# A change to a kernel

A Trainium2 kernel in raw Bass. Each change is traced through the code before it is run; then its result is given, and at the end why.

## The inputs

The reference program's inputs, by name, type and shape:

~~~text
r_dense_features: float32 [2048, 128]
ids: int32 [2048, 26]
tbl_0: float32 [12500, 128]
tbl_1: float32 [125000, 128]
tbl_2: float32 [1000, 128]
tbl_3: float32 [12500, 128]
tbl_4: float32 [1000, 128]
tbl_5: float32 [12500, 128]
tbl_6: float32 [1000, 128]
tbl_7: float32 [1000, 128]
tbl_8: float32 [1000, 128]
tbl_9: float32 [1250, 128]
tbl_10: float32 [1000, 128]
tbl_11: float32 [1250, 128]
tbl_12: float32 [12500, 128]
tbl_13: float32 [1250, 128]
tbl_14: float32 [1000, 128]
tbl_15: float32 [12500, 128]
tbl_16: float32 [1000, 128]
tbl_17: float32 [1250, 128]
tbl_18: float32 [1000, 128]
tbl_19: float32 [12500, 128]
tbl_20: float32 [12500, 128]
tbl_21: float32 [1000, 128]
tbl_22: float32 [12500, 128]
tbl_23: float32 [12500, 128]
tbl_24: float32 [1000, 128]
tbl_25: float32 [1000, 128]
W_top1: float32 [607, 512]
b_top1: float32 [512]
W_top2: float32 [512, 256]
b_top2: float32 [256]
W_top3: float32 [256, 1]
~~~

## The kernel

This version passes the check below.

~~~python
from contextlib import ExitStack
import numpy as np
import concourse.bass as bass
from concourse import mybir
ALU = mybir.AluOpType
ACT = mybir.ActivationFunctionType
F32 = mybir.dt.float32
F32R = mybir.dt.float32r
I32 = mybir.dt.int32
P = 128
FEATURES = 26
VECTORS = FEATURES + 1
SLOT = 32
QUAD = P // SLOT
GROUPS = 4
JJ = -(-VECTORS // GROUPS)
SUBS = 2
TILE = SUBS * P
BATCHES = 4
BQ = P // QUAD // BATCHES
UPPER1, UPPER2 = 512, 256
M1, M2 = UPPER1 // P, UPPER2 // P
LOOKED_UP = [2, 4, 6, 7, 8, 10]
GATHERED = [f for f in range(FEATURES) if f not in LOOKED_UP]
ORDER = LOOKED_UP + GATHERED + [FEATURES]
NL, NG = len(LOOKED_UP), len(GATHERED)
CHUNKS = 8
HALVES = 2
HC = CHUNKS // HALVES
LB = NL // 2
GB = -(-(NG + 1) // 4)
BLOCKS = LB + SUBS * GB
ACT_SAMPLES, DVE_SAMPLES = (0, 1, 2), (3,)
FREE = 1
BANKS = 2
def bank_of(block):
    return block % 2
def blocks_in(bank, blocks=BLOCKS):
    return (blocks - bank + 1) // 2
def gathered_vectors(g):
    return range(4 * g, min(4 * g + 4, NG + 1))
STEPS = M1 + M2 + 1
def build_dlrm_tower(nc, ids, looked_ids, dense, tables, small_tables, w1_pairs, w1_dense, b1, w2, b2, w3, eye,
                     row_numbers, out):
    tiles = dense.shape[0] // TILE
    ctx = ExitStack()
    with ctx:
        def sb(name, shape, dt):
            return ctx.enter_context(nc.sbuf_tensor(name, shape, dt))
        def psum(name, shape):
            return ctx.enter_context(nc.psum_tensor(name, shape, F32))
        def sem(name):
            return ctx.enter_context(nc.semaphore(name))
        w1_raw = sb("w1_raw", [P, JJ, UPPER1], F32)
        w1_hi = sb("w1_hi", [P, JJ, UPPER1], F32R)
        w1_lo = sb("w1_lo", [P, JJ, UPPER1], F32R)
        wd_sum = sb("wd_sum", [P, UPPER1], F32)
        wd_hi = sb("wd_hi", [P, UPPER1], F32R)
        wd_lo = sb("wd_lo", [P, UPPER1], F32R)
        w2_hi = sb("w2_hi", [P, M1, UPPER2], F32R)
        w2_lo = sb("w2_lo", [P, M1, UPPER2], F32R)
        w3_sb = sb("w3_sb", [P, M2], F32)
        b1_sb = sb("b1_sb", [P, M1], F32)
        b2_sb = sb("b2_sb", [P, M2], F32)
        eye_sb = sb("eye_sb", [P, P], F32)
        rown_sb = sb("rown_sb", [P, CHUNKS], F32)
        table_hi = sb("table_hi", [P, NL, CHUNKS, P], F32R)
        table_lo = sb("table_lo", [P, NL, CHUNKS, P], F32R)
        idx = [sb(f"idx{u}", [P, FEATURES], I32) for u in range(SUBS)]
        spread = sb("spread", [P, NL, TILE], I32)
        onehot = sb("onehot", [P, CHUNKS, TILE], F32R)
        rows = [sb(f"rows{u}", [P, NG + 1, P], F32) for u in range(SUBS)]
        vectors = sb("vectors", [P, TILE, SLOT], F32)
        x_hi = sb("x_hi", [P, TILE], F32R)
        x_lo = sb("x_lo", [P, TILE], F32R)
        pairs = sb("pairs", [P, JJ, P], F32)
        pairs_hi = sb("pairs_hi", [P, JJ, TILE], F32R)
        pairs_lo = sb("pairs_lo", [P, JJ, TILE], F32R)
        r1 = sb("r1", [P, M1, TILE], F32)
        r1_hi = sb("r1_hi", [P, M1, TILE], F32R)
        r1_lo = sb("r1_lo", [P, M1, TILE], F32R)
        r2 = sb("r2", [P, M2, TILE], F32)
        y = sb("y", [1, TILE], F32)
        stage = vectors[:].rearrange("p s v -> p (s v)")
        table_raw = stage[:, 0:NL * CHUNKS * P].rearrange("p (f c d) -> p f c d", f=NL, c=CHUNKS)
        at = NL * CHUNKS * P
        wd_raw = stage[:, at:at + 2 * UPPER1].rearrange("p (c n) -> p c n", c=2)
        w2_raw = stage[:, at + 2 * UPPER1:at + 2 * UPPER1 + M1 * UPPER2].rearrange("p (k n) -> p k n", k=M1)
        ps_v = [psum(f"ps_v{b}", [P, 512]) for b in range(2)]
        ps_g = [psum(f"ps_g{b}", [P, BQ, P]) for b in range(2)]
        ps_h = [psum(f"ps_h{b}", [P, 512]) for b in range(2)]
        constants_in = sem("constants_in")
        tables_in = sem("tables_in")
        small_weights_in = sem("small_weights_in")
        w1_in = sem("w1_in")
        rounded = sem("rounded")
        summed = sem("summed")
        tables_split = sem("tables_split")
        weights_split = sem("weights_split")
        stage_read = sem("stage_read")
        pads_zeroed = sem("pads_zeroed")
        idx_in = [sem(f"idx_in{u}") for u in range(SUBS)]
        dense_in = [sem(f"dense_in{u}") for u in range(SUBS)]
        rows_in = [sem(f"rows_in{u}") for u in range(SUBS)]
        rows_used = [sem(f"rows_used{u}") for u in range(SUBS)]
        gathering = sem("gathering")
        spread_in = sem("spread_in")
        onehot_made = sem("onehot_made")
        onehot_used = sem("onehot_used")
        turned = [sem(f"turned{b}") for b in range(2)]
        vectors_out = [sem(f"vectors_out{b}") for b in range(2)]
        x_hi_out = sem("x_hi_out")
        products = [sem(f"products{b}") for b in range(2)]
        act_moved = sem("act_moved")
        dve_moved = sem("dve_moved")
        pairs_hi_out = sem("pairs_hi_out")
        pairs_split = sem("pairs_split")
        layer = [sem(f"layer{b}") for b in range(2)]
        layer_read = [sem(f"layer_read{b}") for b in range(2)]
        r1_split = sem("r1_split")
        stored = sem("stored")
        y_sent = sem("y_sent")
        block = ctx.enter_context(nc.Block())
        @block.sync
        def _(sp):
            def load_spread(t):
                sp.dma_start(spread[:], looked_ids[:, bass.ds(t * TILE, TILE)].partition_broadcast(P)
                             ).then_inc(spread_in, 16)
            def load_idx(t, u):
                sp.dma_start(idx[u][:], ids[bass.ds(t * TILE + u * P, P), :]).then_inc(idx_in[u], 16)
            def load_dense(t, u):
                sp.dma_start(rows[u][:, NG, :], dense[bass.ds(t * TILE + u * P, P), :]
                             ).then_inc(dense_in[u], 16)
            def store(t):
                bank = (STEPS - 1) % 2
                sp.wait_ge(layer_read[bank], t * blocks_in(bank, STEPS) + (blocks_in(bank, STEPS) + FREE))
                sp.dma_start(out[bass.ds(t * TILE, TILE), :].rearrange("b o -> o b"), y[:]).then_inc(stored, 16)
                sp.wait_ge(stored, t * 16 + 16)
                sp.sem_inc(y_sent, 1)
            sp.sem_inc(y_sent, FREE)
            for u in range(SUBS):
                load_idx(0, u)
            load_spread(0)
            sp.dma_start(rown_sb[:], row_numbers).then_inc(constants_in, 16)
            sp.dma_start(eye_sb[:], eye).then_inc(constants_in, 16)
            for u in range(SUBS):
                load_dense(0, u)
            with sp.Fori(0, tiles - 1) as t:
                sp.wait_ge(onehot_made, t * (NL * HALVES) + NL * HALVES)
                load_spread(t + 1)
                for u in range(SUBS):
                    sp.wait_ge(rows_in[u], t * (16 * NG) + 16 * NG)
                    load_idx(t + 1, u)
                    sp.wait_ge(rows_used[u], t + (1 + FREE))
                    load_dense(t + 1, u)
                store(t)
            store(tiles - 1)
        @block.gpsimd
        def _(pool):
            with pool.Fori(0, tiles) as t:
                for u in range(SUBS):
                    pool.wait_ge(idx_in[u], t * 16 + 16)
                    pool.wait_ge(rows_used[u], t + FREE)
                    pool.sem_inc(gathering, 1)
                    for n, f in enumerate(GATHERED):
                        nc.gpsimd.indirect_dma_start(
                            rows[u][:, n, :], None, tables[f],
                            bass.IndirectOffsetOnAxis(ap=idx[u][:, f:f + 1], axis=0),
                        ).then_inc(rows_in[u], 16)
        @block.tensor
        def _(pe):
            def bank_free(t, b):
                bank = bank_of(b)
                pe.wait_ge(vectors_out[bank], t * blocks_in(bank) + (blocks_in(bank, b) + FREE))
            def look_up(t, l):
                b = l // 2
                if l % 2 == 0:
                    bank_free(t, b)
                to = ps_v[bank_of(b)][:, (l % 2) * TILE:(l % 2 + 1) * TILE]
                for c in range(CHUNKS):
                    if c % HC == 0:
                        pe.wait_ge(onehot_made, t * (NL * HALVES) + (l * HALVES + c // HC + 1))
                    nc.tensor.matmul(to, table_hi[:, l, c, :], onehot[:, c, :], start=c == 0, stop=False)
                    last = nc.tensor.matmul(to, table_lo[:, l, c, :], onehot[:, c, :],
                                            start=False, stop=c == CHUNKS - 1)
                    if c % HC == HC - 1:
                        last.then_inc(turned[bank_of(b)] if l % 2 and c == CHUNKS - 1 else onehot_used, 1)
            def turn(t, u):
                pe.wait_ge(rows_in[u], t * (16 * NG) + 16 * NG)
                pe.wait_ge(dense_in[u], t * 16 + 16)
                for g in range(GB):
                    b = LB + u * GB + g
                    bank_free(t, b)
                    for n, v in enumerate(gathered_vectors(g)):
                        last = nc.tensor.transpose(ps_v[bank_of(b)][:, n * P:(n + 1) * P],
                                                   rows[u][:, v, :], eye_sb[:])
                    last.then_inc(turned[bank_of(b)], 1)
            def multiply_pairs(t, u):
                for bank in range(2):
                    pe.wait_ge(vectors_out[bank],
                               t * blocks_in(bank) + (blocks_in(bank, LB + (u + 1) * GB) + FREE))
                for k in range(BATCHES):
                    before = t * (SUBS * BATCHES) + (u * BATCHES + k - 1 + BANKS)
                    pe.wait_ge(act_moved, before)
                    pe.wait_ge(dve_moved, before)
                    for q in range(BQ):
                        s = u * P + (k * BQ + q) * QUAD
                        last = nc.tensor.matmul(
                            ps_g[k % 2][:, q, 0:QUAD * VECTORS],
                            vectors[:, s:s + QUAD, :].rearrange("p s v -> p (s v)"),
                            vectors[:, s:s + QUAD, 0:VECTORS], start=True, stop=True)
                    last.then_inc(products[k % 2], 1)
            def tower_step(t, step, terms, m=P):
                bank = step % 2
                pe.wait_ge(layer_read[bank], t * blocks_in(bank, STEPS) + (step // 2 + FREE))
                for n, (stationary, moving) in enumerate(terms):
                    last = nc.tensor.matmul(ps_h[bank][0:m, 0:TILE], stationary, moving,
                                            start=n == 0, stop=n == len(terms) - 1)
                last.then_inc(layer[bank], 1)
            def three(w_hi, w_lo, a_hi, a_lo):
                return [(w_hi, a_hi), (w_lo, a_hi), (w_hi, a_lo)]
            def layer1(t):
                pe.wait_ge(pairs_split, t * SUBS + (SUBS + FREE))
                for m in range(M1):
                    c = slice(m * P, m * P + P)
                    terms = three(wd_hi[:, c], wd_lo[:, c], x_hi[:], x_lo[:])
                    for k in range(JJ):
                        terms += three(w1_hi[:, k, c], w1_lo[:, k, c], pairs_hi[:, k, :], pairs_lo[:, k, :])
                    tower_step(t, m, terms)
            def layer2(t):
                pe.wait_ge(r1_split, t * M1 + M1)
                for m in range(M2):
                    c = slice(m * P, m * P + P)
                    terms = []
                    for k in range(M1):
                        terms += three(w2_hi[:, k, c], w2_lo[:, k, c], r1_hi[:, k, :], r1_lo[:, k, :])
                    tower_step(t, M1 + m, terms)
            def layer3(t):
                for step in range(M1, M1 + M2):
                    pe.wait_ge(layer_read[step % 2], t * blocks_in(step % 2, STEPS) + (step // 2 + 1 + FREE))
                tower_step(t, M1 + M2, [(w3_sb[:, m:m + 1], r2[:, m, :]) for m in range(M2)], m=1)
            def subtiles(t):
                for u in range(SUBS):
                    turn(t, u)
                    multiply_pairs(t, u)
            pe.wait_ge(constants_in, 16 * 2)
            pe.wait_ge(tables_split, 1)
            pe.wait_ge(pads_zeroed, 1)
            for l in range(NL):
                look_up(0, l)
            pe.wait_ge(weights_split, 1)
            with pe.Fori(0, tiles - 1) as t:
                subtiles(t)
                for l in range(0, NL - 2):
                    look_up(t + 1, l)
                layer1(t)
                look_up(t + 1, NL - 2)
                layer2(t)
                look_up(t + 1, NL - 1)
                layer3(t)
            subtiles(tiles - 1)
            layer1(tiles - 1)
            layer2(tiles - 1)
            layer3(tiles - 1)
        def block_places(b):
            bank = ps_v[bank_of(b)]
            if b < LB:
                return (bank[:].rearrange("p (v s) -> p v s", v=2),
                        vectors[:, :, 2 * b:2 * b + 2].rearrange("p s v -> p v s"))
            u, g = divmod(b - LB, GB)
            n, first = len(gathered_vectors(g)), NL + 4 * g
            return (bank[:, 0:n * P].rearrange("p (v s) -> p v s", v=n),
                    vectors[:, u * P:(u + 1) * P, first:first + n].rearrange("p s v -> p v s"))
        def share(k, s, g):
            n = len(range(g, VECTORS, GROUPS))
            frm = ps_g[k % 2][SLOT * s:SLOT * s + SLOT, :, s * VECTORS + g:(s + 1) * VECTORS:GROUPS]
            first = k * BQ * QUAD + s
            to = pairs[SLOT * g:SLOT * g + SLOT, 0:n, first:first + (BQ - 1) * QUAD + 1:QUAD]
            return to, frm.rearrange("p q j -> p j q")
        @block.scalar
        def _(act):
            def blocks_out(t, some):
                for b in some:
                    if bank_of(b) == 0:
                        act.wait_ge(turned[0], t * blocks_in(0) + (blocks_in(0, b) + 1))
                        frm, to = block_places(b)
                        nc.scalar.copy(to, frm).then_inc(vectors_out[0], 1)
            def subtile(t, u):
                blocks_out(t, range(LB + u * GB, LB + (u + 1) * GB))
                b = LB + (u + 1) * GB - 1
                act.wait_ge(vectors_out[bank_of(b)], t * blocks_in(bank_of(b)) + (blocks_in(bank_of(b), b) + 1 + FREE))
                nc.scalar.copy(x_hi[:, u * P:(u + 1) * P], vectors[:, u * P:(u + 1) * P, VECTORS - 1]
                               ).then_inc(x_hi_out, 1)
                act.sem_inc(rows_used[u], 1)
                act.wait_ge(pairs_split, t * SUBS + (u + FREE))
                for k in range(BATCHES):
                    act.wait_ge(products[k % 2], t * (SUBS * 2) + (u * 2 + k // 2 + 1))
                    for s in ACT_SAMPLES:
                        for g in range(GROUPS):
                            last = nc.scalar.copy(*share(k, s, g))
                    last.then_inc(act_moved, 1)
                act.wait_ge(act_moved, t * (SUBS * BATCHES) + ((u + 1) * BATCHES + BANKS))
                act.wait_ge(dve_moved, t * (SUBS * BATCHES) + ((u + 1) * BATCHES + BANKS))
                nc.scalar.copy(pairs_hi[:, :, u * P:(u + 1) * P], pairs[:]).then_inc(pairs_hi_out, 1)
            def layer_out(t, step):
                bank = step % 2
                act.wait_ge(layer[bank], t * blocks_in(bank, STEPS) + (step // 2 + 1))
                frm = ps_h[bank][:, 0:TILE]
                if step < M1:
                    bias = b1_sb[:, step:step + 1]
                    nc.scalar.activation(r1[:, step, :], frm, ACT.Relu, bias=bias)
                    last = nc.scalar.activation(r1_hi[:, step, :], frm, ACT.Relu, bias=bias)
                elif step < M1 + M2:
                    m = step - M1
                    last = nc.scalar.activation(r2[:, m, :], frm, ACT.Relu, bias=b2_sb[:, m:m + 1])
                else:
                    act.wait_ge(y_sent, t + FREE)
                    last = nc.scalar.copy(y[:], ps_h[bank][0:1, 0:TILE])
                last.then_inc(layer_read[bank], 1)
            for u in range(SUBS):
                act.sem_inc(rows_used[u], FREE)
            act.sem_inc(vectors_out[0], FREE)
            act.sem_inc(act_moved, BANKS)
            for bank in range(2):
                act.sem_inc(layer_read[bank], FREE)
            act.dma_start(table_raw, small_tables).then_inc(tables_in, 16)
            act.dma_start(wd_raw, w1_dense).then_inc(small_weights_in, 16)
            act.dma_start(w2_raw, w2.rearrange("(k p) n -> p k n", p=P)).then_inc(small_weights_in, 16)
            act.dma_start(w3_sb[:], w3).then_inc(small_weights_in, 16)
            act.dma_start(b1_sb[:], b1).then_inc(small_weights_in, 16)
            act.dma_start(b2_sb[:], b2).then_inc(small_weights_in, 16)
            act.dma_start(w1_raw[:], w1_pairs).then_inc(w1_in, 16)
            act.wait_ge(tables_in, 16)
            for l in range(NL):
                nc.scalar.copy(table_hi[:, l], table_raw[:, l]).then_inc(rounded, 1)
            act.wait_ge(small_weights_in, 16 * 5)
            nc.scalar.copy(w2_hi[:], w2_raw).then_inc(rounded, 1)
            act.wait_ge(summed, 1)
            nc.scalar.copy(wd_hi[:], wd_sum[:]).then_inc(rounded, 1)
            act.wait_ge(w1_in, 16)
            nc.scalar.copy(w1_hi[:], w1_raw[:]).then_inc(rounded, 1)
            act.wait_ge(stage_read, 1)
            act.wait_ge(pads_zeroed, 1)
            blocks_out(0, range(0, LB))
            with act.Fori(0, tiles - 1) as t:
                subtile(t, 0)
                subtile(t, 1)
                blocks_out(t + 1, range(0, LB - 1))
                for step in range(M1):
                    layer_out(t, step)
                layer_out(t, M1)
                layer_out(t, M1 + 1)
                blocks_out(t + 1, range(LB - 1, LB))
                layer_out(t, M1 + M2)
            subtile(tiles - 1, 0)
            subtile(tiles - 1, 1)
            for step in range(STEPS):
                layer_out(tiles - 1, step)
        @block.vector
        def _(dve):
            def half_used(t, l, h):
                if l % 2 and h == HALVES - 1:
                    bank = bank_of(l // 2)
                    dve.wait_ge(turned[bank], t * blocks_in(bank) + (blocks_in(bank, l // 2) + 1))
                else:
                    dve.wait_ge(onehot_used, t * (NL * HALVES - LB) + (l * HALVES - l // 2 + h + 1))
            def make_onehot(t, l, first=False):
                for h in range(HALVES):
                    if l:
                        half_used(t, l - 1, h)
                    elif not first:
                        half_used(t - 1, NL - 1, h)
                    for c in range(h * HC, (h + 1) * HC):
                        last = nc.vector.tensor_scalar(onehot[:, c, :], spread[:, l, :], rown_sb[:, c:c + 1],
                                                       None, ALU.is_equal)
                    last.then_inc(onehot_made, 1)
            def blocks_out(t, some):
                for b in some:
                    if bank_of(b) == 1:
                        dve.wait_ge(turned[1], t * blocks_in(1) + (blocks_in(1, b) + 1))
                        frm, to = block_places(b)
                        nc.vector.tensor_copy(to, frm).then_inc(vectors_out[1], 1)
            def subtile(t, u):
                blocks_out(t, range(LB + u * GB, LB + (u + 1) * GB))
                dve.wait_ge(x_hi_out, t * SUBS + (u + 1))
                nc.vector.tensor_tensor(x_lo[:, u * P:(u + 1) * P], vectors[:, u * P:(u + 1) * P, VECTORS - 1],
                                        x_hi[:, u * P:(u + 1) * P].bitcast(F32), ALU.subtract)
                for k in range(BATCHES):
                    dve.wait_ge(products[k % 2], t * (SUBS * 2) + (u * 2 + k // 2 + 1))
                    for s in DVE_SAMPLES:
                        for g in range(GROUPS):
                            last = nc.vector.tensor_copy(*share(k, s, g))
                    last.then_inc(dve_moved, 1)
                dve.wait_ge(pairs_hi_out, t * SUBS + (u + 1))
                nc.vector.tensor_tensor(pairs_lo[:, :, u * P:(u + 1) * P], pairs[:],
                                        pairs_hi[:, :, u * P:(u + 1) * P].bitcast(F32), ALU.subtract
                                        ).then_inc(pairs_split, 1)
            def split_r1(t, m):
                dve.wait_ge(layer_read[m % 2], t * blocks_in(m % 2, STEPS) + (m // 2 + 1 + FREE))
                nc.vector.tensor_tensor(r1_lo[:, m, :], r1[:, m, :], r1_hi[:, m, :].bitcast(F32),
                                        ALU.subtract).then_inc(r1_split, 1)
            dve.sem_inc(vectors_out[1], FREE)
            dve.sem_inc(dve_moved, BANKS)
            dve.sem_inc(pairs_split, FREE)
            nc.vector.memset(pairs[SLOT * (GROUPS - 1):P, JJ - 1, :], 0.0)
            dve.wait_ge(tables_in, 16)
            for l in range(NL):
                dve.wait_ge(rounded, l + 1)
                last = nc.vector.tensor_tensor(table_lo[:, l], table_raw[:, l], table_hi[:, l].bitcast(F32), ALU.subtract)
            last.then_inc(tables_split, 1)
            dve.wait_ge(small_weights_in, 16 * 5)
            nc.vector.tensor_tensor(wd_sum[:], wd_raw[:, 0, :], wd_raw[:, 1, :], ALU.add).then_inc(summed, 1)
            dve.wait_ge(rounded, NL + 1)
            nc.vector.tensor_tensor(w2_lo[:], w2_raw, w2_hi[:].bitcast(F32), ALU.subtract).then_inc(stage_read, 1)
            dve.wait_ge(stage_read, 1)
            nc.vector.memset(vectors[:, :, VECTORS:SLOT], 0.0).then_inc(pads_zeroed, 1)
            dve.wait_ge(constants_in, 16 * 2)
            dve.wait_ge(spread_in, 16)
            make_onehot(0, 0, first=True)
            make_onehot(0, 1)
            dve.wait_ge(rounded, NL + 2)
            nc.vector.tensor_tensor(wd_lo[:], wd_sum[:], wd_hi[:].bitcast(F32), ALU.subtract)
            for l in range(2, NL):
                make_onehot(0, l)
            dve.wait_ge(rounded, NL + 3)
            blocks_out(0, range(0, LB))
            nc.vector.tensor_tensor(w1_lo[:], w1_raw[:], w1_hi[:].bitcast(F32), ALU.subtract).then_inc(weights_split, 1)
            with dve.Fori(0, tiles - 1) as t:
                subtile(t, 0)
                dve.wait_ge(spread_in, t * 16 + 32)
                make_onehot(t + 1, 0)
                subtile(t, 1)
                for l in range(1, NL - 2):
                    make_onehot(t + 1, l)
                blocks_out(t + 1, range(0, LB - 1))
                make_onehot(t + 1, NL - 2)
                for m in range(M1):
                    split_r1(t, m)
                make_onehot(t + 1, NL - 1)
                blocks_out(t + 1, range(LB - 1, LB))
            subtile(tiles - 1, 0)
            subtile(tiles - 1, 1)
            for m in range(M1):
                split_r1(tiles - 1, m)
def pair_rows():
    row = {}
    at = P + FEATURES
    for i in range(FEATURES):
        row[i, FEATURES] = P + i
        for j in range(i + 1, FEATURES):
            row[i, j] = at
            at += 1
    where = np.full((JJ, GROUPS, SLOT), -1)
    for j in range(VECTORS):
        for i in range(j):
            where[j // GROUPS, j % GROUPS, i] = row[min(ORDER[i], ORDER[j]), max(ORDER[i], ORDER[j])]
    return where.reshape(JJ, P)
def kernel(**inputs):
    import concourse.bacc as bacc
    from concourse.bass_utils import run_bass_kernel_spmd
    a = {k: np.asarray(v) for k, v in inputs.items()}
    where = pair_rows()
    w1 = a["W_top1"]
    w1_pairs = np.zeros((JJ, P, UPPER1), w1.dtype)
    w1_pairs[where >= 0] = w1[where[where >= 0]]
    small = np.zeros((NL, CHUNKS * P, P), np.float32)
    for l, f in enumerate(LOOKED_UP):
        small[l, :len(a[f"tbl_{f}"])] = a[f"tbl_{f}"]
    data = {
        "ids": a["ids"],
        "looked_ids": np.ascontiguousarray(a["ids"][:, LOOKED_UP].T),
        "dense": a["r_dense_features"],
        "small_tables": np.ascontiguousarray(small.reshape(NL, CHUNKS, P, P).transpose(2, 0, 1, 3)),
        "w1_pairs": np.ascontiguousarray(w1_pairs.transpose(1, 0, 2)),
        "w1_dense": np.stack([w1[:P], w1[-P:]], axis=1),
        "b1": np.ascontiguousarray(a["b_top1"].reshape(M1, P).T),
        "w2": a["W_top2"],
        "b2": np.ascontiguousarray(a["b_top2"].reshape(M2, P).T),
        "w3": np.ascontiguousarray(a["W_top3"].reshape(M2, P).T),
        "eye": np.eye(P, dtype=np.float32),
        "row_numbers": np.arange(CHUNKS * P, dtype=np.float32).reshape(CHUNKS, P).T.copy(),
    }
    for f in GATHERED:
        data[f"tbl_{f}"] = a[f"tbl_{f}"]
    nc = bacc.Bacc("TRN2", target_bir_lowering=False, num_devices=1)
    d = {k: nc.dram_tensor(f"in_{k}", v.shape, mybir.dt.from_np(v.dtype), kind="ExternalInput").ap()
         for k, v in data.items()}
    out = nc.dram_tensor("out_y", (a["ids"].shape[0], 1), F32, kind="ExternalOutput").ap()
    build_dlrm_tower(nc, d["ids"], d["looked_ids"], d["dense"], {f: d[f"tbl_{f}"] for f in GATHERED}, d["small_tables"],
                     d["w1_pairs"], d["w1_dense"], d["b1"], d["w2"], d["b2"], d["w3"], d["eye"],
                     d["row_numbers"], out)
    r = run_bass_kernel_spmd(nc, [{f"in_{k}": v for k, v in data.items()}], core_ids=[0])
    return r.results[0]["out_y"]
~~~

## The check

Each version is built for the chip and then run in the instruction-level simulator with its race detector on. The run must end, and the outputs must be finite and agree with the reference within bounds. A version can fail by a data race, a semaphore race, a deadlock, NaN or inf, wrong values, a read of memory that it has not written, or a refusal by the build. The simulator fills memory that was never written with NaN and refuses most reads of bytes that still belong to an earlier tile.

## Change 1, to the kernel above

~~~diff
--- before.py
+++ after.py
@@ -33,6 +33,11 @@
 ACT_SAMPLES, DVE_SAMPLES = (0, 1, 2), (3,)
 FREE = 1
 BANKS = 2
+def gathered_block(u, g):
+    return g if u == 0 else GB + LB + g
+def looked_up_block(l):
+    return GB + l // 2
+LAST_OF_ROWS = [gathered_block(u, GB - 1) for u in range(SUBS)]
 def bank_of(block):
     return block % 2
 def blocks_in(bank, blocks=BLOCKS):
@@ -173,7 +178,7 @@
                 bank = bank_of(b)
                 pe.wait_ge(vectors_out[bank], t * blocks_in(bank) + (blocks_in(bank, b) + FREE))
             def look_up(t, l):
-                b = l // 2
+                b = looked_up_block(l)
                 if l % 2 == 0:
                     bank_free(t, b)
                 to = ps_v[bank_of(b)][:, (l % 2) * TILE:(l % 2 + 1) * TILE]
@@ -189,16 +194,16 @@
                 pe.wait_ge(rows_in[u], t * (16 * NG) + 16 * NG)
                 pe.wait_ge(dense_in[u], t * 16 + 16)
                 for g in range(GB):
-                    b = LB + u * GB + g
+                    b = gathered_block(u, g)
                     bank_free(t, b)
                     for n, v in enumerate(gathered_vectors(g)):
                         last = nc.tensor.transpose(ps_v[bank_of(b)][:, n * P:(n + 1) * P],
                                                    rows[u][:, v, :], eye_sb[:])
                     last.then_inc(turned[bank_of(b)], 1)
             def multiply_pairs(t, u):
+                ready = gathered_block(1, 0) if u == 0 else BLOCKS
                 for bank in range(2):
-                    pe.wait_ge(vectors_out[bank],
-                               t * blocks_in(bank) + (blocks_in(bank, LB + (u + 1) * GB) + FREE))
+                    pe.wait_ge(vectors_out[bank], t * blocks_in(bank) + (blocks_in(bank, ready) + FREE))
                 for k in range(BATCHES):
                     before = t * (SUBS * BATCHES) + (u * BATCHES + k - 1 + BANKS)
                     pe.wait_ge(act_moved, before)
@@ -219,55 +224,60 @@
                 last.then_inc(layer[bank], 1)
             def three(w_hi, w_lo, a_hi, a_lo):
                 return [(w_hi, a_hi), (w_lo, a_hi), (w_hi, a_lo)]
-            def layer1(t):
-                pe.wait_ge(pairs_split, t * SUBS + (SUBS + FREE))
-                for m in range(M1):
-                    c = slice(m * P, m * P + P)
-                    terms = three(wd_hi[:, c], wd_lo[:, c], x_hi[:], x_lo[:])
-                    for k in range(JJ):
-                        terms += three(w1_hi[:, k, c], w1_lo[:, k, c], pairs_hi[:, k, :], pairs_lo[:, k, :])
-                    tower_step(t, m, terms)
-            def layer2(t):
-                pe.wait_ge(r1_split, t * M1 + M1)
-                for m in range(M2):
-                    c = slice(m * P, m * P + P)
-                    terms = []
-                    for k in range(M1):
-                        terms += three(w2_hi[:, k, c], w2_lo[:, k, c], r1_hi[:, k, :], r1_lo[:, k, :])
-                    tower_step(t, M1 + m, terms)
+            def layer1(t, m):
+                if m == 0:
+                    pe.wait_ge(pairs_split, t * SUBS + (SUBS + FREE))
+                c = slice(m * P, m * P + P)
+                terms = three(wd_hi[:, c], wd_lo[:, c], x_hi[:], x_lo[:])
+                for k in range(JJ):
+                    terms += three(w1_hi[:, k, c], w1_lo[:, k, c], pairs_hi[:, k, :], pairs_lo[:, k, :])
+                tower_step(t, m, terms)
+            def layer2(t, m):
+                if m == 0:
+                    pe.wait_ge(r1_split, t * M1 + M1)
+                c = slice(m * P, m * P + P)
+                terms = []
+                for k in range(M1):
+                    terms += three(w2_hi[:, k, c], w2_lo[:, k, c], r1_hi[:, k, :], r1_lo[:, k, :])
+                tower_step(t, M1 + m, terms)
             def layer3(t):
                 for step in range(M1, M1 + M2):
                     pe.wait_ge(layer_read[step % 2], t * blocks_in(step % 2, STEPS) + (step // 2 + 1 + FREE))
                 tower_step(t, M1 + M2, [(w3_sb[:, m:m + 1], r2[:, m, :]) for m in range(M2)], m=1)
-            def subtiles(t):
-                for u in range(SUBS):
-                    turn(t, u)
-                    multiply_pairs(t, u)
             pe.wait_ge(constants_in, 16 * 2)
+            pe.wait_ge(pads_zeroed, 1)
+            turn(0, 0)
             pe.wait_ge(tables_split, 1)
-            pe.wait_ge(pads_zeroed, 1)
             for l in range(NL):
                 look_up(0, l)
+            multiply_pairs(0, 0)
+            turn(0, 1)
+            multiply_pairs(0, 1)
             pe.wait_ge(weights_split, 1)
             with pe.Fori(0, tiles - 1) as t:
-                subtiles(t)
-                for l in range(0, NL - 2):
-                    look_up(t + 1, l)
-                layer1(t)
-                look_up(t + 1, NL - 2)
-                layer2(t)
-                look_up(t + 1, NL - 1)
+                turn(t + 1, 0)
+                for m in range(M1):
+                    layer1(t, m)
+                    look_up(t + 1, m)
+                layer2(t, 0)
+                look_up(t + 1, 4)
+                layer2(t, 1)
+                look_up(t + 1, 5)
                 layer3(t)
-            subtiles(tiles - 1)
-            layer1(tiles - 1)
-            layer2(tiles - 1)
+                turn(t + 1, 1)
+                multiply_pairs(t + 1, 0)
+                multiply_pairs(t + 1, 1)
+            for m in range(M1):
+                layer1(tiles - 1, m)
+            for m in range(M2):
+                layer2(tiles - 1, m)
             layer3(tiles - 1)
         def block_places(b):
             bank = ps_v[bank_of(b)]
-            if b < LB:
+            if GB <= b < GB + LB:
                 return (bank[:].rearrange("p (v s) -> p v s", v=2),
-                        vectors[:, :, 2 * b:2 * b + 2].rearrange("p s v -> p v s"))
-            u, g = divmod(b - LB, GB)
+                        vectors[:, :, 2 * (b - GB):2 * (b - GB) + 2].rearrange("p s v -> p v s"))
+            u, g = (0, b) if b < GB else (1, b - GB - LB)
             n, first = len(gathered_vectors(g)), NL + 4 * g
             return (bank[:, 0:n * P].rearrange("p (v s) -> p v s", v=n),
                     vectors[:, u * P:(u + 1) * P, first:first + n].rearrange("p s v -> p v s"))
@@ -279,26 +289,28 @@
             return to, frm.rearrange("p q j -> p j q")
         @block.scalar
         def _(act):
-            def blocks_out(t, some):
-                for b in some:
-                    if bank_of(b) == 0:
-                        act.wait_ge(turned[0], t * blocks_in(0) + (blocks_in(0, b) + 1))
-                        frm, to = block_places(b)
-                        nc.scalar.copy(to, frm).then_inc(vectors_out[0], 1)
-            def subtile(t, u):
-                blocks_out(t, range(LB + u * GB, LB + (u + 1) * GB))
-                b = LB + (u + 1) * GB - 1
-                act.wait_ge(vectors_out[bank_of(b)], t * blocks_in(bank_of(b)) + (blocks_in(bank_of(b), b) + 1 + FREE))
+            def block_out(t, b):
+                if bank_of(b) == 0:
+                    act.wait_ge(turned[0], t * blocks_in(0) + (blocks_in(0, b) + 1))
+                    if b in LAST_OF_ROWS:
+                        act.sem_inc(rows_used[LAST_OF_ROWS.index(b)], 1)
+                    frm, to = block_places(b)
+                    nc.scalar.copy(to, frm).then_inc(vectors_out[0], 1)
+            def dense_out(t, u):
+                b = gathered_block(u, GB - 1)
+                bank = bank_of(b)
+                act.wait_ge(vectors_out[bank], t * blocks_in(bank) + (blocks_in(bank, b) + 1 + FREE))
                 nc.scalar.copy(x_hi[:, u * P:(u + 1) * P], vectors[:, u * P:(u + 1) * P, VECTORS - 1]
                                ).then_inc(x_hi_out, 1)
-                act.sem_inc(rows_used[u], 1)
-                act.wait_ge(pairs_split, t * SUBS + (u + FREE))
-                for k in range(BATCHES):
-                    act.wait_ge(products[k % 2], t * (SUBS * 2) + (u * 2 + k // 2 + 1))
-                    for s in ACT_SAMPLES:
-                        for g in range(GROUPS):
-                            last = nc.scalar.copy(*share(k, s, g))
-                    last.then_inc(act_moved, 1)
+            def move(t, u, k):
+                if k == 0:
+                    act.wait_ge(pairs_split, t * SUBS + (u + FREE))
+                act.wait_ge(products[k % 2], t * (SUBS * 2) + (u * 2 + k // 2 + 1))
+                for s in ACT_SAMPLES:
+                    for g in range(GROUPS):
+                        last = nc.scalar.copy(*share(k, s, g))
+                last.then_inc(act_moved, 1)
+            def round_pairs(t, u):
                 act.wait_ge(act_moved, t * (SUBS * BATCHES) + ((u + 1) * BATCHES + BANKS))
                 act.wait_ge(dve_moved, t * (SUBS * BATCHES) + ((u + 1) * BATCHES + BANKS))
                 nc.scalar.copy(pairs_hi[:, :, u * P:(u + 1) * P], pairs[:]).then_inc(pairs_hi_out, 1)
@@ -341,27 +353,49 @@
             nc.scalar.copy(w1_hi[:], w1_raw[:]).then_inc(rounded, 1)
             act.wait_ge(stage_read, 1)
             act.wait_ge(pads_zeroed, 1)
-            blocks_out(0, range(0, LB))
+            for b in range(GB):
+                block_out(0, b)
+            dense_out(0, 0)
+            for b in range(GB, GB + LB):
+                block_out(0, b)
+            for k in range(BATCHES):
+                move(0, 0, k)
+            round_pairs(0, 0)
+            for b in range(GB + LB, BLOCKS):
+                block_out(0, b)
+            dense_out(0, 1)
+            for k in range(BATCHES):
+                move(0, 1, k)
             with act.Fori(0, tiles - 1) as t:
-                subtile(t, 0)
-                subtile(t, 1)
-                blocks_out(t + 1, range(0, LB - 1))
+                round_pairs(t, 1)
+                for b in range(GB):
+                    block_out(t + 1, b)
                 for step in range(M1):
                     layer_out(t, step)
+                    if step % 2:
+                        block_out(t + 1, looked_up_block(step))
+                dense_out(t + 1, 0)
                 layer_out(t, M1)
                 layer_out(t, M1 + 1)
-                blocks_out(t + 1, range(LB - 1, LB))
+                block_out(t + 1, looked_up_block(5))
                 layer_out(t, M1 + M2)
-            subtile(tiles - 1, 0)
-            subtile(tiles - 1, 1)
+                for b in range(GB + LB, BLOCKS):
+                    block_out(t + 1, b)
+                dense_out(t + 1, 1)
+                for k in range(BATCHES):
+                    move(t + 1, 0, k)
+                round_pairs(t + 1, 0)
+                for k in range(BATCHES):
+                    move(t + 1, 1, k)
+            round_pairs(tiles - 1, 1)
             for step in range(STEPS):
                 layer_out(tiles - 1, step)
         @block.vector
         def _(dve):
             def half_used(t, l, h):
                 if l % 2 and h == HALVES - 1:
-                    bank = bank_of(l // 2)
-                    dve.wait_ge(turned[bank], t * blocks_in(bank) + (blocks_in(bank, l // 2) + 1))
+                    b = looked_up_block(l)
+                    dve.wait_ge(turned[bank_of(b)], t * blocks_in(bank_of(b)) + (blocks_in(bank_of(b), b) + 1))
                 else:
                     dve.wait_ge(onehot_used, t * (NL * HALVES - LB) + (l * HALVES - l // 2 + h + 1))
             def make_onehot(t, l, first=False):
@@ -374,23 +408,24 @@
                         last = nc.vector.tensor_scalar(onehot[:, c, :], spread[:, l, :], rown_sb[:, c:c + 1],
                                                        None, ALU.is_equal)
                     last.then_inc(onehot_made, 1)
-            def blocks_out(t, some):
-                for b in some:
-                    if bank_of(b) == 1:
-                        dve.wait_ge(turned[1], t * blocks_in(1) + (blocks_in(1, b) + 1))
-                        frm, to = block_places(b)
-                        nc.vector.tensor_copy(to, frm).then_inc(vectors_out[1], 1)
-            def subtile(t, u):
-                blocks_out(t, range(LB + u * GB, LB + (u + 1) * GB))
+            def block_out(t, b):
+                if bank_of(b) == 1:
+                    dve.wait_ge(turned[1], t * blocks_in(1) + (blocks_in(1, b) + 1))
+                    if b in LAST_OF_ROWS:
+                        dve.sem_inc(rows_used[LAST_OF_ROWS.index(b)], 1)
+                    frm, to = block_places(b)
+                    nc.vector.tensor_copy(to, frm).then_inc(vectors_out[1], 1)
+            def dense_out(t, u):
                 dve.wait_ge(x_hi_out, t * SUBS + (u + 1))
                 nc.vector.tensor_tensor(x_lo[:, u * P:(u + 1) * P], vectors[:, u * P:(u + 1) * P, VECTORS - 1],
                                         x_hi[:, u * P:(u + 1) * P].bitcast(F32), ALU.subtract)
-                for k in range(BATCHES):
-                    dve.wait_ge(products[k % 2], t * (SUBS * 2) + (u * 2 + k // 2 + 1))
-                    for s in DVE_SAMPLES:
-                        for g in range(GROUPS):
-                            last = nc.vector.tensor_copy(*share(k, s, g))
-                    last.then_inc(dve_moved, 1)
+            def move(t, u, k):
+                dve.wait_ge(products[k % 2], t * (SUBS * 2) + (u * 2 + k // 2 + 1))
+                for s in DVE_SAMPLES:
+                    for g in range(GROUPS):
+                        last = nc.vector.tensor_copy(*share(k, s, g))
+                last.then_inc(dve_moved, 1)
+            def split_pairs(t, u):
                 dve.wait_ge(pairs_hi_out, t * SUBS + (u + 1))
                 nc.vector.tensor_tensor(pairs_lo[:, :, u * P:(u + 1) * P], pairs[:],
                                         pairs_hi[:, :, u * P:(u + 1) * P].bitcast(F32), ALU.subtract
@@ -417,29 +452,52 @@
             dve.wait_ge(constants_in, 16 * 2)
             dve.wait_ge(spread_in, 16)
             make_onehot(0, 0, first=True)
-            make_onehot(0, 1)
             dve.wait_ge(rounded, NL + 2)
             nc.vector.tensor_tensor(wd_lo[:], wd_sum[:], wd_hi[:].bitcast(F32), ALU.subtract)
-            for l in range(2, NL):
+            dve.wait_ge(rounded, NL + 3)
+            nc.vector.tensor_tensor(w1_lo[:], w1_raw[:], w1_hi[:].bitcast(F32), ALU.subtract).then_inc(weights_split, 1)
+            for b in range(GB):
+                block_out(0, b)
+            for l in range(1, NL):
                 make_onehot(0, l)
-            dve.wait_ge(rounded, NL + 3)
-            blocks_out(0, range(0, LB))
-            nc.vector.tensor_tensor(w1_lo[:], w1_raw[:], w1_hi[:].bitcast(F32), ALU.subtract).then_inc(weights_split, 1)
+                if l == 1:
+                    dense_out(0, 0)
+                if l % 2 == 0:
+                    block_out(0, looked_up_block(l - 1))
+            block_out(0, looked_up_block(NL - 1))
+            for k in range(BATCHES):
+                move(0, 0, k)
+            split_pairs(0, 0)
+            for b in range(GB + LB, BLOCKS):
+                block_out(0, b)
+            dense_out(0, 1)
+            for k in range(BATCHES):
+                move(0, 1, k)
             with dve.Fori(0, tiles - 1) as t:
-                subtile(t, 0)
+                block_out(t + 1, 1)
+                split_pairs(t, 1)
+                for b in range(2, GB):
+                    block_out(t + 1, b)
                 dve.wait_ge(spread_in, t * 16 + 32)
                 make_onehot(t + 1, 0)
-                subtile(t, 1)
-                for l in range(1, NL - 2):
-                    make_onehot(t + 1, l)
-                blocks_out(t + 1, range(0, LB - 1))
-                make_onehot(t + 1, NL - 2)
                 for m in range(M1):
-                    split_r1(t, m)
-                make_onehot(t + 1, NL - 1)
-                blocks_out(t + 1, range(LB - 1, LB))
-            subtile(tiles - 1, 0)
-            subtile(tiles - 1, 1)
+                    if m < M1 - 1:
+                        split_r1(t, m)
+                        make_onehot(t + 1, m + 1)
+                split_r1(t, M1 - 1)
+                dense_out(t + 1, 0)
+                block_out(t + 1, looked_up_block(3))
+                make_onehot(t + 1, 4)
+                make_onehot(t + 1, 5)
+                for b in range(GB + LB, BLOCKS):
+                    block_out(t + 1, b)
+                dense_out(t + 1, 1)
+                for k in range(BATCHES):
+                    move(t + 1, 0, k)
+                split_pairs(t + 1, 0)
+                for k in range(BATCHES):
+                    move(t + 1, 1, k)
+            split_pairs(tiles - 1, 1)
             for m in range(M1):
                 split_r1(tiles - 1, m)
 def pair_rows():
~~~

### Trace

1. The hunks in order.
   - Constants: `gathered_block`, `looked_up_block` and `LAST_OF_ROWS` renumber the ps_v blocks.
   - PE: `look_up`, `turn` and the `ready` count in `multiply_pairs` use the new numbers. `layer1` and `layer2` go one m at a time. Prologue, loop and tail are reordered.
   - `block_places`: new map from block to `vectors` slots.
   - ACT and DVE helpers: `block_out`, `dense_out`, `move`, `round_pairs`/`split_pairs`. The `rows_used` increment moves into `block_out`.
   - ACT prologue, loop and tail are reordered.
   - DVE `half_used` uses the new number, and its prologue, loop and tail are reordered.

2. Numbering. NL=6, NG=20, so GB=6, LB=3, BLOCKS=15. Rows u=0 take blocks 0..5, lookups 6,7,8, rows u=1 take 9..14. Even blocks (8 per tile) go to bank 0 and ACT; odd ones (7) go to bank 1 and DVE. LAST_OF_ROWS=[5,14]. `block_places(7)` gives slots 2:4; block 9 gives u=1, g=0; blocks 5 and 14 have n=1, first=26. Every slot 0..26 is covered.

3. Does the order of issue match the numbers? PE issues turn(0,0), six lookups, turn(0,1). The loop gives turn(t+1,0), lookups 0..3 between layer1 steps, 4 and 5 after layer2 steps, then turn(t+1,1). That is 0..14 each tile. ACT copies 0,2,4,6,8,10,12,14 and DVE 1,3,5,7,9,11,13, also in order. The counts hold.

4. Readiness of `vectors`. In `multiply_pairs(0,0)`, ready=9: bank 0 needs 5+1 (0,2,4,6,8) and bank 1 needs 4+1 (1,3,5,7). For u=1, ready=15 gives 8+1 and 7+1. Pads are zeroed before PE starts. In the loop, blocks 13 and 14 may still be copied while u=0 multiplies, but they write samples 128..255 and the products read 0..127.

5. Can tile t+1 overwrite `vectors` still read for tile t? turn(t+1,0) follows multiply_pairs(t,1) on PE, and the Trainium skill (TensorE page) states that matmuls complete in program order, so `turned` for block 0 of t+1 proves those reads over. In the prologue, copies overwrite the staging alias: ACT first waits `stage_read`, and DVE has waited `rounded` NL+1 after ACT's last staging read.

6. `rows_used[0]` now has two incrementing engines: ACT's initial FREE and DVE at block 5. Could DVE's meet Pool's first wait for 1? DVE's increment needs `turned[1]`, hence turn(0,0), hence `rows_in[0]`, hence Pool past that wait. It cannot. At block 5, `turned[1]` reaches 3 in tile 0 after all u=0 transposes, so SP's wait for 2 protects the dense row. `rows_used[1]` comes only from ACT: its initial FREE, then block 14, where `turned[0]` reaches 8.

7. Prologue run. DVE makes onehot 0 (`onehot_made`=2), splits the weights, then copies 1,3,5. ACT copies 0,2,4, waits `vectors_out[1]`≥4, and writes x_hi. PE starts lookup 0. DVE's onehot 1 waits `onehot_used` 1 and 2; dense_out waits `x_hi_out` 1. onehot 2 waits `onehot_used` 3 and `turned[0]`≥3+1, produced by lookup 1. Onehot 4 waits `turned[1]`≥4 from lookup 3, then block 7 is copied. Lookup 4 needs `vectors_out[0]`≥5, given by ACT's block 6. Nothing circles.

8. First loop trip. PE's block 2 needs ACT's block 0, after round_pairs(0,1), which needs only moves already issued. DVE copies block 1 and then split_pairs(0,1) meets `pairs_hi_out`=2, making `pairs_split`=4−1=3 including FREE; layer1 waits exactly 2+1. Lookup 0 of tile 1 needs block 4 out. ACT then does steps 0,1 and block 6, for which lookup 1 precedes layer1 step 2. Its onehot follows split_r1(0,0), which needs ACT step 0: available.

9. Later in the trip: lookup 3's onehot follows split_r1(0,2), needing ACT step 2, which follows block 6: available. DVE then waits step 3 and `x_hi_out`=3, both from ACT, copies 7 and makes onehots 4 and 5. Layer2 waits `r1_split`=4, already issued. ACT's block 8 waits lookup 5, issued before layer3. Then 9..14 alternate. A middle trip shifts each count by 8, 7, 4 or 3 per tile consistently.

10. SP: iteration t needs `onehot_made` 12(t+1), `rows_in` and `rows_used` of tile t, all done before trip t's turn(t+1,·). Loads for t+1 precede store(t), while store(t-1) needs layer3(t-1), run in trip t−1. The `spread_in` threshold 16t+32 comes from that load, issued after tile t's last one-hot. No cycle.

11. Is x_hi overwritten under layer1? ACT's dense_out(t+1,0) follows layer_out(t,3), which waits for layer1's last step; DVE's x_lo write waits `x_hi_out`. pairs_hi and pairs_lo of t+1 are written later still. DVE's earlier reads of x_hi precede `pairs_split`, which layer1 waited for.

12. `pairs` reuse: ACT's move(t,1,0) waits `pairs_split`≥2t+2, so split_pairs(t,0) has read. DVE's move(t,1) follows its own split, which waited for ACT's rounding. For u=0 the same holds with split_pairs(t,1). PE runs ahead into multiply_pairs(t,1), but k=0 needs 8t+5 in both moved semaphores (batch 2 out), so ps_g is never written under a reader. ACT reads quadrants 0..2 and DVE quadrant 3, which the PSUM page of the Trainium skill allows at the same time.

13. Weights, r1, r2, tail. `weights_split` follows wd_lo and w1_lo and is awaited before layer1. layer_out(t+1,0) follows layer_out(t,5), so r1_hi is read and r1 split by then. The tail runs round_pairs and split_pairs(tiles-1,1), then steps 0..6, one each. No tensor grows.

14. No fault remains. The riskiest new access is ACT's early write of x_hi for t+1 beside layer1(t); it closes on `act.wait_ge(layer[bank], ...)` in layer_out(t,3). The forecast is a clean run.

Verdict before the run: it passes the check (chance of passing: 90 in 100).

### Result

The version failed with a data race.

~~~text
RaceCondition: Single-core race (core 0)
WRITE(pairs) without proper synchronization with prior op READ(pairs) which is DVE instruction #181, but this WRITE is only synchronized with DVE instructions through #180.
Prior Instruction I-1906 : DVE TensorTensor wait:S[pairs_hi_out]>=R[DVE_tmp_1829] out=[dt.float32r@pairs_lo_set:[[1792, 128], [256, 7], [1, 128]]] in=[dt.float32@pairs_set:[[896, 128], [1, 896]], dt.float32@pairs_hi_set:[[1792, 128], [256, 7], [1, 128]]] op=AluOpType.subtract  update:S[pairs_split]++1
Current Instruction I-1910 : DVE TensorCopy wait:S[products0]>=R[DVE_tmp_1907] out=[dt.float32@pairs_set+3:[[896, 32], [128, 7], [4, 8]]] in=[dt.float32@ps_g0_set+98385:[[1024, 32], [4, 7], [128, 8]]] 
~~~

## Trying a fix

The message names DVE twice: I-1906 is DVE #181, the `pairs` read of `split_pairs` for u=0; I-1910 is the first TensorCopy of batch 0, writing `pairs` from sample 3 after a wait on `products0`, but synchronized only through #180. Change 1's loop puts `move(t + 1, 1, k)` straight after `split_pairs(t + 1, 0)`. PE's `multiply_pairs(t + 1, 1)` waits for `vectors_out`, all raised before that split, and for earlier moves, so `products` proves nothing about the split. In the old `subtile`, and still in the prologue, DVE block copies lay between split and products. Program order alone is no completion wait. While `pairs` stays one buffer, a repair must make DVE await its split before overwriting it. ACT's `move` does so through `pairs_split`; the same wait in DVE's helper covers both u.

~~~diff
--- before.py
+++ after.py
@@ -421,4 +421,6 @@
                                         x_hi[:, u * P:(u + 1) * P].bitcast(F32), ALU.subtract)
             def move(t, u, k):
+                if k == 0:
+                    dve.wait_ge(pairs_split, t * SUBS + (u + FREE))
                 dve.wait_ge(products[k % 2], t * (SUBS * 2) + (u * 2 + k // 2 + 1))
                 for s in DVE_SAMPLES:
~~~

For tile t the wait counts FREE plus 2t+u splits, exactly those DVE has issued before `move(t, u, 0)`, so it can always be met and every prior read of `pairs` is then complete. Later increments come from DVE itself after the wait, so no semaphore race arises, and no memory is added. For u=0 the block copies already ordered it. The remaining risk is a second fault in the reordered loop; retracing `vectors`, `x_hi`, `rows_used` and `ps_g` finds none. Chance of passing: 90 in 100.

The patched version passed the check.

The clean run confirms that the fault is closed and that nothing else in the reordered loop trips the check; the patched version was not run on a chip. The patch cures it: for u=1 it adds the order that was missing. It gives up any start of DVE's u=1 copies before its u=0 split has finished, since `pairs` stays one buffer. For u=0 the added wait asks for order already there.

## Why change 1 failed

On DVE, a same-engine write after a read needs a wait that follows the read's completion, or an explicit drain between them: that is the check's rule. Before the change, PE needed DVE's later block copies, counted in `vectors_out[1]`, before it made the products.

Harm on a chip is unclear. The stale same-engine case measured on the Trainium skill's VectorE page is a read after a write, while this fault is a write after a read. By that page's held model this copy is not held, since its start quadrants match those of the last PSUM read and the last SBUF write, so it need not wait until the split has finished.

The trace in hindsight. Step 12 went wrong: "DVE's move(t,1) follows its own split, which waited for ACT's rounding." It took program order on DVE for completion of the split's read. ACT's wait was quoted, but no wait was sought for DVE, although the same step computed the 8t+5 that releases batch 0. The u=0 moves alone meet that count.

"For u=0 the same holds" is also false as a reason for DVE's move. That reuse is safe because PE passes `layer1`'s `pairs_split` wait before the next tile's products.

Step 14's "No fault remains" falls with step 12. Step 9's "shifts each count by 8, 7, 4 or 3" is too narrow: `x_hi_out`, `pairs_hi_out` and `pairs_split` move by 2 per tile, `onehot_used` by 9 and `onehot_made` by 12. Steps 4 and 11, on `vectors` and `x_hi`, hold in the patched version.

To carry over. When a reordering puts a read of a buffer ahead of a write to the same bytes on one engine's queue, trace the write's wait back to the read's completion. Check what instructions formerly stood between them, since their increments may have carried that order.
